# A change to a kernel

A Trainium2 kernel in Tile for eight cores. Each change is traced through the code before it is run; then its result is given, and at the end why.

## The inputs

From the reference program:

~~~python
kernel_name = 'mk_seq_preln_d2_jaxref_r8_e19150'
~~~

The reference program's inputs, by name, type and shape, before any split over the cores:

~~~text
L0_attn_x: bfloat16 [4, 1024, 128]
L0_attn_W_qkv: bfloat16 [384, 128]
L0_attn_W_out: bfloat16 [128, 128]
L0_ffn_w_freq_real: bfloat16 [128, 128]
L0_ffn_w_freq_imag: bfloat16 [128, 128]
L0_ffn_bias: bfloat16 [128]
L1_attn_Wq: bfloat16 [8, 8]
L1_attn_Wk: bfloat16 [8, 8]
L1_attn_Wv: bfloat16 [8, 8]
L1_attn_Wu: bfloat16 [128, 128]
L1_attn_bu: bfloat16 [128]
L1_ffn_wg1: bfloat16 [128, 32]
L1_ffn_bg1: bfloat16 [32]
L1_ffn_wg2: bfloat16 [32, 8]
L1_ffn_w_in: bfloat16 [8, 128, 256]
L1_ffn_w_out: bfloat16 [8, 256, 128]
~~~

## The kernel

This version passes the check below. Parts that the changes do not touch are left out, as marked.

~~~python
import ml_dtypes
import numpy as np
import concourse.bass as bass
from concourse import mybir
from concourse.libnrt import (
    PhysicalAddress,
    get_dma_mask_from_physical,
    logical_to_physical_core_id,
)
BF = mybir.dt.bfloat16
F32 = mybir.dt.float32
ACTF = mybir.ActivationFunctionType
ALU = mybir.AluOpType
AX = mybir.AxisListType
POOL = mybir.EngineType.Pool
EPS = 1e-5
NODE = 128
BIG = 3.3e38
SAFE = 1e30
def input_shard_spec():
    return {}
def _consts():
    p = np.arange(128)
    ident = np.eye(128, dtype=np.float32)
# ... lines 25 to 44 left out
def kernel(tc, ins, outs):
# ... lines 46 to 60 left out
    ):
        wide = tc.psum_pool(name="sps", bufs=3)
        sps = wide.__enter__()
        def keep(shape, dt, name):
            return kp.tile(shape, dt, name=name)
        xv = ins["L0_attn_x"].rearrange("b (m p two) d -> b two p m d", p=128, two=2)
        X = keep([128, 2, 4, 128], BF, "X")
# ... lines 68 to 70 left out
        def xload(src, m0, m1):
            side = par if src == 0 else 1 - par
            nc.sync.dma_start(
                out=X[:, src, m0:m1, :],
                in_=xv[bass.ds(bat, 1), bass.ds(side, 1), :, m0:m1, :].rearrange("b t p m d -> p (b t m) d"),
            )
# ... lines 77 to 110 left out
        ident = cb[:, 0:128]
# ... lines 112 to 118 left out
        G = [keep([128, 4, 2, 130 if m == 0 else 128], BF, f"G{m}") for m in range(4)]
        R = [keep([128, 128], BF, f"R{m}") for m in range(4)]
# ... lines 121 to 129 left out
        VP = [keep([128, 4, 4, 8, 2, 9], BF, f"VP{l}") for l in range(2)]
        PD = keep([128, 8, 384], BF, "PD")
        nc.gpsimd.memset(VP[0][:, 0].rearrange("p a b c d -> p (a b c d)"), 0.0)
        def v_ones(l, eng):
            for i in range(2):
                rows = slice(64 * i, 64 * i + 64)
                col = lambda k: VP[l][rows, :, :, :, k, 8].rearrange("p a b c -> p (a b c)")
                eng.memset(col(i), 1.0)
                eng.memset(col(1 - i), 0.0)
# ... lines 139 to 151 left out
        Mx = keep([128, 128], BF, "Mx")
        bd = keep([128, 3, 128], BF, "bd")
        KP = [[keep([128, 4, 2, 64], BF, f"KP{l}{m}") for m in range(4)] for l in range(2)]
        QM = [[keep([128, 8, 128], BF, f"QM{l}{m}") for m in range(4)] for l in range(2)]
        XT = [[keep([128, 4, 2, 32], BF, f"XT{l}{m}") for m in range(4)] for l in range(2)]
        XD = [[keep([128, 4, 2, 64], BF, f"XD{l}{m}") for m in range(4)] for l in range(2)]
        XS = [keep([128, 128], BF, f"XS{m}") for m in range(4)]
        XT3 = keep([128, 4, 128], BF, "XT3")
        OB = ops.tile([128, 512], F32, name="OB")
        O = OB[:, 0:288].rearrange("p (b h d) -> p b h d", b=2, h=16)
        X2 = [keep([128, 128], F32, f"x2b{m}") for m in range(4)]
        X3 = [keep([128, 128], F32, f"x3_{m}") for m in range(4)]
        GT = keep([128, 4, 8], F32, "GT")
        slow = [False]
        last_exp = [None]
        AUX = ops.tile([128, 512], F32, name="AUX")
        turn = [0]
        lane = [None]
        def view(ap, shape, dt):
            ap = ap[0 : shape[0], :]
            if dt == BF:
                ap = ap.bitcast(BF)
            ap = ap[:, 0 : int(np.prod(shape[1:]))]
            return ap if len(shape) == 2 else ap.rearrange("p (a b) -> p a b", b=shape[2])
        def ms1(shape, dt, name):
            if lane[0] is None:
                turn[0] ^= 1
            k = turn[0] if lane[0] is None else lane[0]
            return view(AUX[:, 256 + 128 * k : 384 + 128 * k], shape, dt)
        held = [False]
        def big(shape, dt, name):
            assert not held[0]
            held[0] = lane[0] is not None
            return view(AUX[:, 0:256], shape, dt)
        def give():
            held[0] = False
        def ln_stats(xs):
            n = len(xs)
            st = wp.tile([128, n, 6], F32, tag=f"st{n}", name="st")
            ag = wp.tile([128, n, 2], F32, tag=f"ag{n}", bufs=4, name="ag")
            for i, x in enumerate(xs):
                nc.vector.bn_stats(st[:, i, :], x)
            for i in range(n):
                nc.vector.bn_aggr(ag[:, i, :], st[:, i, :])
            ve = wp.tile([128, n], F32, tag=f"ve{n}", name="ve")
            nc.vector.tensor_scalar_add(ve[:], ag[:, :, 1], EPS)
            rs = wp.tile([128, n], F32, tag=f"rs{n}", bufs=4, name="rs")
            nc.gpsimd.tensor_tensor(rs[:], ve[:], nhalf[:, 0:n], ALU.pow)
            return ag, rs
        def ln_apply(xs, outs_, ag, rs):
            for i, (x, o) in enumerate(zip(xs, outs_)):
                nc.vector.tensor_scalar(
                    o, x, ag[:, i, 0:1], rs[:, i : i + 1], op0=ALU.subtract, op1=ALU.mult
                )
        def layernorm(xs, outs_):
            ln_apply(xs, outs_, *ln_stats(xs))
        def qk_mm(l, m, qp, kp_):
            xt = XT[l][m]
            wq, wk = [(wt if l == 0 else bd)[:, i, :] for i in range(2)]
            nc.tensor.matmul(
                qp.rearrange("p (a b) -> p a b", a=4), lhsT=wq, rhs=xt[:, :, 0, :], start=True, stop=True
            )
            nc.tensor.matmul(
                kp_, lhsT=wk, rhs=xt[:].rearrange("p a b c -> p (a b c)"), start=True, stop=True
            )
        def v_mm(l, m, tiles, pv):
            wv = (wt if l == 0 else bd)[:, 2, :]
            for k, i in enumerate(tiles):
                nc.tensor.matmul(
                    pv[:, k, :], lhsT=XD[l][m][:, i].rearrange("p a b -> p (a b)"), rhs=wv, start=True, stop=True
                )
        def x_dup(l, m):
            nc.gpsimd.tensor_copy(
                XD[l][m][:], XT[l][m][:].rearrange("p a s c -> p a (s c)").unsqueeze(2).broadcast_to([128, 4, 2, 64])
            )
        def q_copy(qp):
            qs = wp.tile([128, 128], BF, tag="qs", bufs=6, name="qs")
            nc.vector.tensor_copy(qs[:], qp)
            return qs
        def q_mask(l, m, qs, a, b, eng=None):
            (eng or nc.vector).tensor_tensor(
                QM[l][m][:, a:b, :], qs[:].unsqueeze(1).broadcast_to([128, b - a, 128]), hm[:, a:b, :], ALU.mult
            )
        def v_copy(l, m, i, pv):
            nc.vector.tensor_tensor(
                VP[l][:, m, i : i + 2, :, :, 0:8].rearrange("p a b c d -> p (a b) c d"),
                pv.rearrange("p a (b c d) -> p (a b) c d", c=2, d=8),
                halfm.unsqueeze(1).unsqueeze(3).broadcast_to([128, 16, 2, 8]), ALU.mult,
            )
        def k_copy(l, m, kk):
            nc.vector.tensor_tensor(
                KP[l][m][:], kk.rearrange("p (a c) -> p a c", a=4).unsqueeze(2).broadcast_to([128, 4, 2, 64]),
                oddm.unsqueeze(1).unsqueeze(3).broadcast_to([128, 4, 2, 64]), ALU.mult,
            )
        later = []
        def qkv(l, m, qk=None):
            mine = qk is None
            x_dup(l, m)
            if mine:
                while held[0]:
                    yield
                    yield
                qk = ms1([128, 128], F32, "qq"), big([128, 256], F32, "kk")
                qk_mm(l, m, *qk)
            yield
            qs = q_copy(qk[0])
            if (l, m) in ((0, 1), (1, 3)):
                q_mask(l, m, qs, 0, 4)
                q_mask(l, m, qs, 4, 8)
            else:
                for a in range(0, 8, 4):
                    later.append(((l, m), lambda a=a: q_mask(l, m, qs, a, a + 4, nc.gpsimd)))
            k_copy(l, m, qk[1])
            if mine:
                give()
            yield
            for i in range(0, 4, 2):
                while held[0]:
                    yield
                    yield
                pv = big([128, 2, 128], F32, "vv")
                v_mm(l, m, range(i, i + 2), pv)
                yield
                v_copy(l, m, i, pv)
                give()
                yield
        def x_norm(m, ag, rs, eng=None):
            xn = wp.tile([128, 2, 128], BF, tag="xn0", bufs=4, name="xn0")
            for s_ in range(2):
                (eng or nc.vector).tensor_scalar(
                    xn[:, s_, :], X[:, s_, m, :], ag[:, s_, 0:1], rs[:, s_ : s_ + 1], op0=ALU.subtract, op1=ALU.mult
                )
            return xn
        def x_transpose(tp, xn):
            for s in range(2):
                nc.tensor.transpose(tp[:, s, :], xn[:, s, :], ident)
        def x_copy(m, tp):
            nc.vector.tensor_copy(
                XT[0][m][:].rearrange("p a s c -> p s a c"), tp.rearrange("p s (a c) -> p s a c", a=4)
            )
# ... lines 292 to 295 left out
        def x_bn(m, s_):
            nc.vector.bn_stats(st0[:, m, s_, :], X[:, s_, m, :])
        def x_aggr(m):
            for s_ in range(2):
                nc.vector.bn_aggr(ag0[:, m, s_, :], st0[:, m, s_, :])
        def x_rstd(m0, m1):
            nc.vector.tensor_scalar_add(ve0[:, m0:m1, :], ag0[:, m0:m1, :, 1], EPS)
            for m in range(m0, m1):
                nc.gpsimd.tensor_tensor(rs0[:, m, :], ve0[:, m, :], nhalf[:, 0:2], ALU.pow)
        def prep0(m):
            xn = x_norm(m, ag0[:, m], rs0[:, m])
            yield
            tp = ms1([128, 2, 128], BF, "tpx")
            x_transpose(tp, xn)
            yield
            x_copy(m, tp)
            yield
            yield from qkv(0, m)
        def freq_weights():
            yield
            while held[0]:
                yield
                yield
            ab = big([128, 2, 128], F32, "ab")
            for i, terms in enumerate((((0, 0), (1, 1)), ((1, 0), (0, 2)))):
                n = 0
                for w_, c_ in terms:
                    for part_ in range(2):
                        nc.tensor.matmul(
                            ab[:, i, :], lhsT=wf[:, w_, :], rhs=cf[:, 2 * c_ + part_, :], start=n == 0, stop=n == 3
                        )
                        n += 1
            yield
            abs_ = keep([128, 2, 2, 128], BF, "abs_")
            nc.vector.tensor_copy(abs_[:, 0], ab)
            yield
            yield
            nc.vector.tensor_tensor(abs_[:, 1], ab, abs_[:, 0], ALU.subtract)
            give()
            yield
            yield
            yield
            mm = ms1([128, 128], F32, "mm")
            n = 0
            for i, c_ in ((0, 0), (1, 2)):
                for pa, pc in ((0, 0), (0, 1), (1, 0)):
                    nc.tensor.matmul(
                        mm, lhsT=abs_[:, pa, i, :], rhs=cf[:, 2 * c_ + pc, :], start=n == 0, stop=n == 5
                    )
                    n += 1
            yield
            nc.vector.tensor_scalar_mul(Mx[:], mm, 1.0 / 128)
            yield
        def bd_weights():
            t1s = keep([8, 3, 128], BF, "t1s")
            yield
            while held[0]:
                yield
                yield
            t = big([8, 2, 128], F32, "t1"), ms1([8, 1, 128], F32, "t1")
            for i in range(3):
                nc.tensor.matmul(t[i // 2][:, i % 2, :], lhsT=w8[:, i, :], rhs=rep8, start=True, stop=True)
            yield
            nc.vector.tensor_copy(t1s[:, 0:2, :], t[0])
            nc.vector.tensor_copy(t1s[:, 2:3, :], t[1])
            give()
            yield
            yield
            yield
            while held[0]:
                yield
                yield
            t = big([128, 2, 128], F32, "t2"), ms1([128, 1, 128], F32, "t2")
            for i in range(3):
                nc.tensor.matmul(t[i // 2][:, i % 2, :], lhsT=rep8, rhs=t1s[:, i, :], start=True, stop=True)
            yield
            for i in range(2):
                n = 2 - i
                nc.vector.tensor_tensor(
                    bd[:, 2 * i : 2 * i + n, :], t[i], blockm.unsqueeze(1).broadcast_to([128, n, 128]), ALU.mult
                )
            give()
            yield
        def transposed(src, dst):
            tp = ms1([128, 128], BF, "tp")
            nc.tensor.transpose(tp[:], src, ident)
            nc.vector.tensor_copy(dst, tp[:])
        def attn_out(o, w, res, dst, slot):
            r = wp.tile([128, 16], F32, tag="r", name="r")
            nc.vector.reciprocal(r[:], o[:, :, 8])
            on = wp.tile([128, 128], BF, tag="on", name="on")
            nc.vector.tensor_tensor(
                on[:].rearrange("p (h d) -> p h d", d=8), o[:, :, 0:8],
                r[:].unsqueeze(2).broadcast_to([128, 16, 8]), ALU.mult,
            )
            yield
            tp = ms1([128, 128], BF, "tp")
            nc.tensor.transpose(tp[:], on[:], ident)
            nc.vector.scalar_tensor_tensor(
                accs[:, slot, :], o[:, :, 8], 0.0, r[:], op0=ALU.max, op1=ALU.max
            )
            yield
            ont = wp.tile([128, 128], BF, tag="ont", name="ont")
            nc.vector.tensor_copy(ont[:], tp[:])
            yield
            pr = ms1([128, 128], F32, "pr")
            nc.tensor.matmul(pr[:], lhsT=ont[:], rhs=w, start=True, stop=True)
            yield
            nc.vector.tensor_tensor(dst, pr[:], res, ALU.add)
        def mid(m):
            x1 = wp.tile([128, 128], F32, tag="x1", name="x1")
            yield from attn_out(O[:, m % 2], wt[:, 3, :], X[:, 0, m, :], x1[:], m)
            ag, rs = ln_stats([x1[:]])
            x1b = wp.tile([128, 128], F32, tag="x1b", name="x1b")
            nc.gpsimd.tensor_tensor(x1b[:], x1[:], brow[:, 0, :], ALU.add)
            yield
            yield
            yield
            yield
            xn = wp.tile([128, 128], BF, tag="xn1", name="xn")
            ln_apply([x1[:]], [xn[:]], ag, rs)
            yield
            tp = ms1([128, 128], BF, "tp")
            nc.tensor.transpose(tp[:], xn[:], ident)
            yield
            xt = wp.tile([128, 128], BF, tag="xt1", name="xt")
            nc.vector.tensor_copy(xt[:], tp)
            yield
            pr = ms1([128, 128], F32, "pr")
            nc.tensor.matmul(pr[:], lhsT=xt[:], rhs=Mx[:], start=True, stop=True)
            yield
            x2 = wp.tile([128, 128], F32, tag="x2", name="x2")
            nc.vector.tensor_tensor(x2[:], pr[:], x1b[:], ALU.add)
            ag, rs = ln_stats([x2[:]])
            nc.gpsimd.tensor_tensor(X2[m][:], x2[:], brow[:, 1, :], ALU.add)
            yield
            yield
            yield
            yield
            xn2 = wp.tile([128, 128], BF, tag="xn1", name="xn2")
            ln_apply([x2[:]], [xn2[:]], ag, rs)
            yield
            tp = ms1([128, 128], BF, "tp")
            nc.tensor.transpose(tp[:], xn2[:], ident)
            yield
            nc.vector.tensor_copy(XS[m][:], tp[:])
            send(m, lambda r: R[m][:], XS[m][:], lambda r: r ^ 1)
            nc.gpsimd.tensor_copy(XT[1][m][:, :, 0, :], XS[m][:].rearrange("p (a c) -> p a c", a=4))
            for _ in range(6):
                yield
            nc.vector.tensor_copy(XT[1][m][:, :, 1, :], R[m][:].rearrange("p (a c) -> p a c", a=4))
            yield
            yield from qkv(1, m)
        def post(m):
            yield from attn_out(O[:, m % 2], wt[:, 4, :], X2[m][:], X3[m][:], 4 + m)
            ag, rs = ln_stats([X3[m][:]])
            yield
            yield
            yield
            yield
            xn = wp.tile([128, 128], BF, tag="xn1", name="xn")
            ln_apply([X3[m][:]], [xn[:]], ag, rs)
            yield
            tp = ms1([128, 128], BF, "tp")
            nc.tensor.transpose(tp[:], xn[:], ident)
            yield
            nc.vector.tensor_copy(XT3[:, m, :], tp[:])
            yield
        units = []
        for l in range(2):
            for m in range(4):
                for j in range(4 * m + 3):
                    units.append((l, m, j // 4, j % 4, max(0, j - 4 * m + 1)))
        NU = len(units)
        sp_of, p_of, sp_done = {}, {}, set()
        ready = {}
        gens = {}
        def scores(t):
            sp_done.add(t)
            l, m, mj, i, diag = units[t]
            g = gens.get((l, m))
            while g is not None and g not in over and g not in started:
                fill()
                part()
                part()
            while any(k == (l, m) for k, _ in later):
                later.pop(0)[1]()
            sp = sps.tile([128, 8, 128], F32, tag="sps", name="sp")
            if diag == 3:
                sp = sp[:].rearrange("p a b -> p (a b)")[:, 0:512].rearrange("p (a b) -> p a b", b=64)
                parts = [(0, 32, 32, 1, 0, 8), (32, 64, 96, 3, 0, 8)]
            elif diag == 2:
                parts = [(64 * c, 64 * c + 64, 64, 1 + c, 4 * k, 4 * k + 4) for k in range(2) for c in range(2)]
            else:
                parts = [(0, 128, 0, i, 4 * k, 4 * k + 4) for k in range(2)]
            for c0, c1, q0, i, a, b in parts:
                nc.tensor.matmul(
                    sp[:, a:b, c0:c1], lhsT=KP[l][mj][:, i].rearrange("p a b -> p (a b)"),
                    rhs=QM[l][m][:, a:b, q0 : q0 + c1 - c0], start=True, stop=True,
                )
            sp = sp if diag == 3 else sp[:]
            sp_of[t] = sp if diag < 2 else sp.rearrange("p a (b c) -> p a b c", b=2)
        def edge(diag):
            if diag == 2:
                return PD[:, :, 0:256].rearrange("p a (b c) -> p a b c", b=2)[:, :, :, 64:128]
            v = PD[:].rearrange("p a (b c) -> p a b c", c=32)
            return v[:, :, 1:12:10, :]
        def expo(t):
            l, m, mj, i, diag = units[t]
            scale = (8.0 if l == 0 else 128.0) ** -0.5
            if diag >= 2:
                p, dst = PD, edge(diag)
            else:
                p = pp.tile([128, 8, 128], BF, tag="p", name="p")
                dst = p[:]
            last_exp[0] = nc.scalar.activation(dst, sp_of.pop(t), ACTF.Exp, scale=scale)
            p_of[t] = p
        def masks(t):
            l, m, mj, i, diag = units[t]
            if diag == 0:
                return
            if diag == 3:
                v = edge(3)
                nc.vector.tensor_tensor(v, v, mk[:].unsqueeze(1).unsqueeze(1).broadcast_to([128, 8, 2, 32]), ALU.min)
            else:
                v = p_of[t][:, :, 0:32] if diag == 1 else PD[:, :, 192:224]
                nc.vector.tensor_tensor(v, v, mk[:].unsqueeze(1).broadcast_to([128, 8, 32]), ALU.min)
        def values(t):
            l, m, mj, i, diag = units[t]
            p = p_of.pop(t)
            wins = {2: ((128, 2),), 3: ((0, 1), (256, 3))}.get(diag, ((0, i),))
            for at, k in wins:
                for h in range(8):
                    nc.tensor.matmul(
                        O[:, m % 2, 2 * h : 2 * h + 2, :], lhsT=p[:, h, at : at + 128], rhs=VP[l][:, mj, k, h, :, :],
                        start=mj == 0 and i == 0 and h == 0 and diag < 2, stop=diag == 3 and k == 3 and h == 7,
                        skip_group_check=True,
                    )
            if diag == 3:
                ready[(l, m)] = True
        active = [None, None]
        started = set()
        over = []
        def fill():
            for i in range(2):
                if active[i] is None and queue and queue[0][0]():
                    active[i] = queue.pop(0)[1]
        def part():
            for i in range(2):
                if active[i] is not None:
                    lane[0] = i
                    try:
                        next(active[i])
                    except StopIteration:
                        over.append(active[i])
                        active[i] = None
            lane[0] = None
        def slot(t):
            if t < NU:
                expo(t)
            if t + 2 < NU and t + 2 not in sp_done:
                scores(t + 2)
            if 0 <= t - 1 < NU:
                masks(t - 1)
            fill()
            part()
            if later:
                later.pop(0)[1]()
            if 0 <= t - 2 < NU:
                values(t - 2)
            part()
        yes = lambda: True
        queue = []
        for m in range(2, 4):
            gens[(0, m)] = prep0(m)
        for m in range(4):
            gens[(1, m)] = mid(m)
        after = lambda l, m: (lambda: ready.get((l, m), False))
# ... lines 574 to 578 left out
        SPLIT = 4
        with tc.manual_schedule(engines=engines):
            T = [sps.tile([128, 2, 512], F32, tag="sps", name=f"T{i}") for i in range(3)]
# ... lines 582 to 584 left out
            def warm(n, cols=400):
                for _ in range(n):
                    nc.tensor.matmul(T[2][:, 1, 0:cols], lhsT=ident, rhs=cb[:, 0:cols], start=True, stop=True)
# ... lines 588 to 643 left out
            x_copy(1, tp1)
            gens[(0, 1)] = qkv(0, 1)
            next(gens[(0, 1)])
            scores(2)
            x_rstd(2, 4)
            next(gens[(0, 1)])
            lane[0] = None
            started.add(gens[(0, 1)])
            scores(3)
            lane[0] = 1
            active[1] = gens[(0, 1)]
            next(gens[(0, 1)])
            lane[0] = None
            for t in range(SPLIT):
                slot(t)
        with tc.collective(
            replica_groups=[list(range(8))],
            shared_outs=[t[:] for t in R + G],
            sems=9,
        ) as cc:
            def send(k, dst, src, to, local=False, last=()):
                sem = cc.sems[k]
                for arm in tc.SwitchCoreId([POOL], n=2 * NODE):
                    me = arm.logical % 8
                    base = arm.logical - me
                    phys = lambda r: logical_to_physical_core_id(base + r, arm.node_id_4, trn_type="TRN2")
                    target = to(me)
                    if target is not None:
                        pa = PhysicalAddress.from_phys(phys(target))
                        mask = get_dma_mask_from_physical(phys(me), phys(target))
                        cc.remote_dma(
                            dst(me), src, remote_sem=sem, pid=pa.pnc, routing_id=pa.rid, dma_engine_mask=mask,
                            local_sem=cc.sems[8] if local else None,
                        )
                        if last:
                            cc.wait_inc(
                                cc.sems[8], len(last) * mask.bit_count(), acquire_for_writing=list(last),
                                block_collective=True,
                            )
                    got = [r for r in range(8) if to(r) == me]
                    if got:
                        n = sum(get_dma_mask_from_physical(phys(r), phys(me)).bit_count() for r in got)
                        cc.wait_inc(sem, n, acquire=[dst(r) for r in got])
            bad = keep([128, 128], F32, "bad")
            bads = keep([128, 17], F32, "bads")
            def own_flag(first):
                n0, n1 = (0, 7) if first else (7, 8)
                dst = bad[:, 0:112] if first else bads[:, 0:16]
                nc.vector.tensor_scalar(
                    dst, accs[:, n0:n1, :].rearrange("p a b -> p (a b)"), SAFE, 1.0, op0=ALU.is_le, op1=ALU.subtract
                )
                if first:
                    nc.vector.tensor_reduce(bads[:, 16:17], bad[:, 0:112], AX.X, ALU.add)
            def own_count():
                with nc.allow_low_precision(reason="integer counts up to 128 are exact in bf16"):
                    nc.vector.tensor_reduce(G[0][:, 0, 0, 128:129], bads[:], AX.X, ALU.add)
            def all_flag():
                fs = wp.tile([128, 1], F32, tag="fl", name="fs")
                nc.vector.tensor_reduce(fs[:], G[0][:, :, :, 128].rearrange("p a b -> p (a b)"), AX.X, ALU.add)
                fb = wp.tile([128, 1], BF, tag="fb", name="fb")
                nc.vector.tensor_copy(fb[:], fs[:])
                pf = ms1([1, 1], F32, "pf")
                nc.tensor.matmul(pf[:], lhsT=fb[:], rhs=ones[:], start=True, stop=True)
                nc.vector.tensor_scalar(flag[:], pf[:], -0.5, None, op0=ALU.is_lt)
            def after_exp(inst):
                if slow[0]:
                    return
                tc.add_manual_dep(
                    inst.ins, last_exp[0].ins.name,
                    mybir.DependencyInfo(mybir.DependencyClass.NoSync, mybir.DependencyReason.DATA),
                    reason="tables",
                )
            def gates(m0, n, xt3, pg, pl):
                def small(name):
                    return wp.tile([128, n, 8], F32, tag=f"{name}{n}", name=name)
                lg, mx, z, th, den, ex, gm = [small(v) for v in ("lg", "mx", "z", "th", "den", "ex", "gm")]
                sm = wp.tile([128, n], F32, tag=f"sm{n}", name="sm")
                g1 = wp.tile([32 * n, 128], BF, tag=f"g1{n}", name="g1")
# ... lines 722 to 754 left out
            def gate_one(m, xt3, pg, pl):
                def small(name, w=8):
                    return wp.tile([128, w], F32, tag=f"{name}s", name=name)
                mx, th, den, ex, gm = [small(v) for v in ("mx", "th", "den", "ex", "gm")]
                neg, sm = small("neg", 1), small("sm", 1)
                g1 = wp.tile([32, 128], BF, tag="g1s", name="g1")
# ... lines 761 to 786 left out
            def tail():
                def steps(g, n):
                    for _ in range(n):
                        next(g)
                H = [sps.tile([128, 2, 512], F32, tag="sps", name=f"tail{i}") for i in range(3)]
# ... lines 792 to 795 left out
                def hidden(m, eg):
                    for k in range(8):
                        e, t = 4 * eg + k // 2, k % 2
                        nc.tensor.matmul(
                            place[m, eg][:, k // 4, 128 * (k % 4) : 128 * (k % 4) + 128],
                            lhsT=win[:, e, 128 * t : 128 * t + 128], rhs=XT3[:, m, :], start=True, stop=True,
                        )
                def gelu(m, eg):
                    hh[m, eg] = pp.tile([128, 8, 128], BF, tag="p", name="hh")
                    after_exp(
                        nc.scalar.activation(
                            hh[m, eg][:].rearrange("p a b -> p (a b)"), place[m, eg][:].rearrange("p a b -> p (a b)"), ACTF.Gelu
                        )
                    )
                def outs(m, eg, ks=range(4)):
                    po[m, eg] = ring[eg].rearrange("p (a b) -> p a b", a=4)
                    for k in ks:
                        for t in range(2):
                            nc.tensor.matmul(
                                (apart if (m, eg) == (3, 1) and k >= 1 else po[m, eg])[:, k, :],
                                lhsT=hh[m, eg][:, 2 * k + t, :], rhs=wout[:, 4 * eg + k, t, :],
                                start=t == 0, stop=t == 1, skip_group_check=True,
                            )
                def scaled(m, eg):
                    ww[m, eg] = wp.tile([128, 4, 128], BF, tag="wy", bufs=8, name="wy")
                    nc.vector.tensor_tensor(
                        ww[m, eg][:], po[m, eg],
                        GT[:, m, 4 * eg : 4 * eg + 4].unsqueeze(2).broadcast_to([128, 4, 128]), ALU.mult,
                    )
                def final(m):
                    return G[m][:, 0, 0, 0:128]
                def pool_sum(m):
                    a = wp.tile([128, 4, 128], BF, tag="pa", name="pa")
                    nc.vector.tensor_tensor(a[:], ww[m, 0][:], ww[m, 1][:], ALU.add)
                    b = wp.tile([128, 2, 128], BF, tag="pb", name="pb")
                    nc.gpsimd.tensor_tensor(b[:], a[:, 0:2, :], a[:, 2:4, :], ALU.add)
                    c = wp.tile([128, 128], F32, tag="pc", name="pc")
                    nc.gpsimd.tensor_tensor(c[:], b[:, 0, :], X3[m][:], ALU.add)
                    nc.gpsimd.tensor_tensor(final(m), b[:, 1, :], c[:], ALU.add)
                def total(m):
                    return H[0][:, 0, 0:128] if m == 3 else AUX[:, 0:128]
                def pe_sum(m, eg):
                    y = total(m)
                    for k in range(4):
                        nc.tensor.matmul(
                            y, lhsT=ident,
                            rhs=(ww[m, eg][:, k, :] if eg == 0 or m < 3 else ww[m, eg][1][:, k, :] if k < 3 else ww[m, eg][0][:, 0, :]),
                            start=eg == 0 and k == 0, stop=eg == 1 and k == 3, skip_group_check=True,
                        )
                def add(m):
                    y = total(m)
                    nc.vector.tensor_tensor(final(m), y, X3[m][:], ALU.add)
                def scaled_split(m, eg):
                    halves = [wp.tile([128, 1 + 2 * i, 128], BF, tag=f"wz{i}", bufs=1, name="wz") for i in range(2)]
                    for k in range(1, 4):
                        nc.scalar.activation(
                            halves[1][:, k - 1, :], apart[:, k, :], ACTF.Copy, scale=GT[:, m, 4 * eg + k : 4 * eg + k + 1]
                        )
                    nc.vector.tensor_scalar(
                        halves[0][:, 0, :], po[m, eg][:, 0, :], GT[:, m, 4 * eg : 4 * eg + 1], None, op0=ALU.mult
                    )
                    ww[m, eg] = halves
# ... lines 858 to 869 left out
                st = wp.tile([128, 6], F32, tag="st3", name="st3")
                ag = wp.tile([128, 2], F32, tag="ag3", name="ag3")
                ve = wp.tile([128, 1], F32, tag="ve3", name="ve3")
                rs = wp.tile([128, 1], F32, tag="rs3", name="rs3")
                p3 = attn_out(O[:, 1], wt[:, 4, :], X2[3][:], X3[3][:], 7)
                next(p3)
                steps(g012, 2)
                next(p3)
                steps(g012, 1)
                next(p3)
                steps(g012, 1)
                outs(0, 0, range(2))
# ... lines 882 to 904 left out
                xn = wp.tile([128, 128], BF, tag="xn1", name="xn3")
# ... lines 906 to 953 left out
            def moe(sps, m, xt3, x3, last):
                po = None
                for eg in range(2):
                    hp = sps.tile([128, 8, 128], F32, tag="sps", name="hp")
# ... lines 958 to 960 left out
                    hh = pp.tile([128, 8, 128], BF, tag="p", name="hh")
                    after_exp(nc.scalar.activation(hh[:], hp[:], ACTF.Gelu))
                    if po is None:
                        po = sps.tile([128, 8, 128], F32, tag="sps", name="po")
# ... lines 965 to 970 left out
                    w = wp.tile([128, 4, 128], BF, tag="wy", bufs=8, name="wy")
# ... lines 972 to 994 left out
            def recompute():
# ... lines 996 to 998 left out
                BM = keep([128, 1920], BF, "BM")
                XI = keep([128, 8, 128], BF, "XI")
                XB = keep([128, 8, 128], F32, "XB")
                QS = keep([128, 8, 128], BF, "QS")
                KS = keep([128, 8, 128], BF, "KS")
                VS = keep([128, 8, 128], BF, "VS")
                S = keep([128, 1024], F32, "S")
                P = keep([128, 8, 128], BF, "P")
                PT = keep([128, 8, 128], BF, "PT")
                ON = keep([128, 128], BF, "ON")
                nc.sync.dma_start(out=BM[:], in_=bm_d[:, :])
                with tc.For_i(0, 4, 1) as b:
# ... lines 1011 to 1015 left out
                    for l in range(2):
                        wq, wk, wv = [(wt if l == 0 else bd)[:, i, :] for i in range(3)]
                        scale = (8.0 if l == 0 else 128.0) ** -0.5
                        with tc.For_i(0, 8, 1) as c:
                            at = (slice(None), bass.ds(c, 1), slice(None))
                            xn = wp.tile([128, 128], BF, tag="xn1", name="sxn")
                            layernorm([XB[at].rearrange("p a d -> p (a d)")], [xn[:]])
                            xt = wp.tile([128, 128], BF, tag="xt1", name="sxt")
                            transposed(xn[:], xt[:])
                            kq = sps.tile([128, 3, 128], F32, tag="sps", name="skq")
# ... lines 1026 to 1030 left out
                        with tc.For_i(0, 8, 1) as c:
                            at = (slice(None), bass.ds(c, 1), slice(None))
                            with tc.For_i(0, 16, 1) as h:
                                qm = wp.tile([128, 128], BF, tag="sqm", name="sqm")
# ... lines 1035 to 1038 left out
                                sp = sps.tile([128, 1024], F32, tag="sps", name="ssp")
# ... lines 1040 to 1045 left out
                                mx = wp.tile([128, 1], F32, tag="smx", name="smx")
                                nc.vector.tensor_reduce(mx[:], S[:], AX.X, ALU.max)
                                nc.vector.tensor_scalar_mul(mx[:], mx[:], -scale)
                                den = wp.tile([128, 1], F32, tag="sden", name="sden")
# ... lines 1050 to 1052 left out
                                tp = sps.tile([128, 8, 128], BF, tag="sps", name="stp")
# ... lines 1054 to 1064 left out
                            ont = wp.tile([128, 128], BF, tag="ont", name="sont")
# ... lines 1066 to 1068 left out
                            x = wp.tile([128, 128], F32, tag="x2", name="sx")
# ... lines 1070 to 1072 left out
                            xn = wp.tile([128, 128], BF, tag="xn1", name="sxn")
                            layernorm([x[:]], [xn[:]])
                            xt = wp.tile([128, 128], BF, tag="xt1", name="sxt")
# ... lines 1076 to 1081 left out
                            else:
# ... lines 1083 to 1085 left out
                                y = wp.tile([128, 128], BF, tag="sy", name="sy")
# ... lines 1087 to 1094 left out
            with tc.manual_schedule(engines=engines):
# ... lines 1096 to 1099 left out
                while any(active) or queue:
                    fill()
                    part()
                    part()
                tail()
        unsafe = nc.values_load(flag[0:1, 0:1], min_val=0, max_val=1)
        with tc.If(unsafe == 1, preferred_fallthrough_block=False):
            recompute()
~~~

## The check

Each version is built for the chip and then run in the instruction-level simulator with its race detector on. The run must end, and the outputs must be finite and agree with the reference within bounds. A version can fail by a data race, a semaphore race, a deadlock, NaN or inf, wrong values, a read of memory that it has not written, or a refusal by the build. The simulator fills memory that was never written with NaN and refuses most reads of bytes that still belong to an earlier tile. Tile gives a tile its slot at its first write; tiles of one tag take their slots in the order in which the code first writes them, while other ready work may be reordered; a deadlock over slots is found when the kernel is built. The race detector takes semaphore waits and drains, with what follows from them, as order. Queue order serves between TensorE's matmuls and transposes, except in the row-tile case below; on another engine it does not order a compute instruction's write after an earlier compute instruction's read, whatever the distance. It also counts as data races, when nothing orders them, two engines on one PSUM bank and 32-partition quadrant, reads included; two matmuls from different row tiles of one tiling mode into one bank and quadrant; and two Pool instructions in which different Q7 cores both read or both write the same 16 partitions, the cores being counted from each operand's start partition. A wait on an engine's compute instruction covers its earlier compute instructions. Most reads of SBUF or PSUM bytes last written under another tensor's name are refused, padding included.

## Change 1, to the kernel above

~~~diff
--- before.py
+++ after.py
@@ -205,6 +205,11 @@
                 )
         def layernorm(xs, outs_):
             ln_apply(xs, outs_, *ln_stats(xs))
+        def on_dve(ns, aux=False, ob=False, pool=0):
+            return dict(on="D", ns=ns, aux=aux, ob=ob, pool=pool, big=False, dup=False, needs=None)
+        def on_pe(ns, big=False, dup=False, pool=0, needs=None):
+            return dict(on="P", ns=ns, aux=True, ob=False, pool=pool, big=big, dup=dup, needs=needs)
+        done, o_read = set(), set()
         def qk_mm(l, m, qp, kp_):
             xt = XT[l][m]
             wq, wk = [(wt if l == 0 else bd)[:, i, :] for i in range(2)]
@@ -244,37 +249,29 @@
                 oddm.unsqueeze(1).unsqueeze(3).broadcast_to([128, 4, 2, 64]), ALU.mult,
             )
         later = []
-        def qkv(l, m, qk=None):
-            mine = qk is None
+        def qkv(l, m):
+            yield on_pe(200, big=True, pool=600, needs="bd" if l else None)
             x_dup(l, m)
-            if mine:
-                while held[0]:
-                    yield
-                    yield
-                qk = ms1([128, 128], F32, "qq"), big([128, 256], F32, "kk")
-                qk_mm(l, m, *qk)
-            yield
+            qk = ms1([128, 128], F32, "qq"), big([128, 256], F32, "kk")
+            qk_mm(l, m, *qk)
+            dve = (l, m) in ((0, 1), (1, 3))
+            yield on_dve(1470 if dve else 800, aux=True)
             qs = q_copy(qk[0])
-            if (l, m) in ((0, 1), (1, 3)):
+            if dve:
                 q_mask(l, m, qs, 0, 4)
                 q_mask(l, m, qs, 4, 8)
             else:
-                for a in range(0, 8, 4):
-                    later.append(((l, m), lambda a=a: q_mask(l, m, qs, a, a + 4, nc.gpsimd)))
+                for a in range(0, 8, 2):
+                    later.append(((l, m), lambda a=a: q_mask(l, m, qs, a, a + 2, nc.gpsimd)))
             k_copy(l, m, qk[1])
-            if mine:
-                give()
-            yield
+            give()
             for i in range(0, 4, 2):
-                while held[0]:
-                    yield
-                    yield
+                yield on_pe(132, big=True, dup=True)
                 pv = big([128, 2, 128], F32, "vv")
                 v_mm(l, m, range(i, i + 2), pv)
-                yield
+                yield on_dve(335, aux=True)
                 v_copy(l, m, i, pv)
                 give()
-                yield
         def x_norm(m, ag, rs, eng=None):
             xn = wp.tile([128, 2, 128], BF, tag="xn0", bufs=4, name="xn0")
             for s_ in range(2):
@@ -303,19 +300,16 @@
             for m in range(m0, m1):
                 nc.gpsimd.tensor_tensor(rs0[:, m, :], ve0[:, m, :], nhalf[:, 0:2], ALU.pow)
         def prep0(m):
+            yield on_dve(446)
             xn = x_norm(m, ag0[:, m], rs0[:, m])
-            yield
+            yield on_pe(132)
             tp = ms1([128, 2, 128], BF, "tpx")
             x_transpose(tp, xn)
-            yield
+            yield on_dve(200, aux=True)
             x_copy(m, tp)
-            yield
             yield from qkv(0, m)
         def freq_weights():
-            yield
-            while held[0]:
-                yield
-                yield
+            yield on_pe(530, big=True)
             ab = big([128, 2, 128], F32, "ab")
             for i, terms in enumerate((((0, 0), (1, 1)), ((1, 0), (0, 2)))):
                 n = 0
@@ -325,16 +319,13 @@
                             ab[:, i, :], lhsT=wf[:, w_, :], rhs=cf[:, 2 * c_ + part_, :], start=n == 0, stop=n == 3
                         )
                         n += 1
-            yield
+            yield on_dve(335, aux=True)
             abs_ = keep([128, 2, 2, 128], BF, "abs_")
             nc.vector.tensor_copy(abs_[:, 0], ab)
-            yield
-            yield
+            yield on_dve(335, aux=True)
             nc.vector.tensor_tensor(abs_[:, 1], ab, abs_[:, 0], ALU.subtract)
             give()
-            yield
-            yield
-            yield
+            yield on_pe(400)
             mm = ms1([128, 128], F32, "mm")
             n = 0
             for i, c_ in ((0, 0), (1, 2)):
@@ -343,44 +334,37 @@
                         mm, lhsT=abs_[:, pa, i, :], rhs=cf[:, 2 * c_ + pc, :], start=n == 0, stop=n == 5
                     )
                     n += 1
-            yield
+            yield on_dve(200, aux=True)
             nc.vector.tensor_scalar_mul(Mx[:], mm, 1.0 / 128)
-            yield
+            done.add("Mx")
         def bd_weights():
             t1s = keep([8, 3, 128], BF, "t1s")
-            yield
-            while held[0]:
-                yield
-                yield
+            yield on_pe(200, big=True)
             t = big([8, 2, 128], F32, "t1"), ms1([8, 1, 128], F32, "t1")
             for i in range(3):
                 nc.tensor.matmul(t[i // 2][:, i % 2, :], lhsT=w8[:, i, :], rhs=rep8, start=True, stop=True)
-            yield
+            yield on_dve(535, aux=True)
             nc.vector.tensor_copy(t1s[:, 0:2, :], t[0])
             nc.vector.tensor_copy(t1s[:, 2:3, :], t[1])
             give()
-            yield
-            yield
-            yield
-            while held[0]:
-                yield
-                yield
+            yield on_pe(200, big=True)
             t = big([128, 2, 128], F32, "t2"), ms1([128, 1, 128], F32, "t2")
             for i in range(3):
                 nc.tensor.matmul(t[i // 2][:, i % 2, :], lhsT=rep8, rhs=t1s[:, i, :], start=True, stop=True)
-            yield
+            yield on_dve(535, aux=True)
             for i in range(2):
                 n = 2 - i
                 nc.vector.tensor_tensor(
                     bd[:, 2 * i : 2 * i + n, :], t[i], blockm.unsqueeze(1).broadcast_to([128, n, 128]), ALU.mult
                 )
             give()
-            yield
+            done.add("bd")
         def transposed(src, dst):
             tp = ms1([128, 128], BF, "tp")
             nc.tensor.transpose(tp[:], src, ident)
             nc.vector.tensor_copy(dst, tp[:])
         def attn_out(o, w, res, dst, slot):
+            yield on_dve(460, ob=True)
             r = wp.tile([128, 16], F32, tag="r", name="r")
             nc.vector.reciprocal(r[:], o[:, :, 8])
             on = wp.tile([128, 128], BF, tag="on", name="on")
@@ -388,19 +372,20 @@
                 on[:].rearrange("p (h d) -> p h d", d=8), o[:, :, 0:8],
                 r[:].unsqueeze(2).broadcast_to([128, 16, 8]), ALU.mult,
             )
-            yield
-            tp = ms1([128, 128], BF, "tp")
-            nc.tensor.transpose(tp[:], on[:], ident)
             nc.vector.scalar_tensor_tensor(
                 accs[:, slot, :], o[:, :, 8], 0.0, r[:], op0=ALU.max, op1=ALU.max
             )
-            yield
+            o_read.add(divmod(slot, 4))
+            yield on_pe(66)
+            tp = ms1([128, 128], BF, "tp")
+            nc.tensor.transpose(tp[:], on[:], ident)
+            yield on_dve(131, aux=True)
             ont = wp.tile([128, 128], BF, tag="ont", name="ont")
             nc.vector.tensor_copy(ont[:], tp[:])
-            yield
+            yield on_pe(66)
             pr = ms1([128, 128], F32, "pr")
             nc.tensor.matmul(pr[:], lhsT=ont[:], rhs=w, start=True, stop=True)
-            yield
+            yield on_dve(700 if slot < 7 else 200, aux=True, pool=550)
             nc.vector.tensor_tensor(dst, pr[:], res, ALU.add)
         def mid(m):
             x1 = wp.tile([128, 128], F32, tag="x1", name="x1")
@@ -408,59 +393,47 @@
             ag, rs = ln_stats([x1[:]])
             x1b = wp.tile([128, 128], F32, tag="x1b", name="x1b")
             nc.gpsimd.tensor_tensor(x1b[:], x1[:], brow[:, 0, :], ALU.add)
-            yield
-            yield
-            yield
-            yield
+            yield on_dve(256)
             xn = wp.tile([128, 128], BF, tag="xn1", name="xn")
             ln_apply([x1[:]], [xn[:]], ag, rs)
-            yield
+            yield on_pe(66)
             tp = ms1([128, 128], BF, "tp")
             nc.tensor.transpose(tp[:], xn[:], ident)
-            yield
+            yield on_dve(131, aux=True)
             xt = wp.tile([128, 128], BF, tag="xt1", name="xt")
             nc.vector.tensor_copy(xt[:], tp)
-            yield
+            yield on_pe(66, needs="Mx")
             pr = ms1([128, 128], F32, "pr")
             nc.tensor.matmul(pr[:], lhsT=xt[:], rhs=Mx[:], start=True, stop=True)
-            yield
+            yield on_dve(700, aux=True, pool=550)
             x2 = wp.tile([128, 128], F32, tag="x2", name="x2")
             nc.vector.tensor_tensor(x2[:], pr[:], x1b[:], ALU.add)
             ag, rs = ln_stats([x2[:]])
             nc.gpsimd.tensor_tensor(X2[m][:], x2[:], brow[:, 1, :], ALU.add)
-            yield
-            yield
-            yield
-            yield
+            yield on_dve(256)
             xn2 = wp.tile([128, 128], BF, tag="xn1", name="xn2")
             ln_apply([x2[:]], [xn2[:]], ag, rs)
-            yield
+            yield on_pe(66)
             tp = ms1([128, 128], BF, "tp")
             nc.tensor.transpose(tp[:], xn2[:], ident)
-            yield
+            yield on_dve(131, aux=True, pool=2800)
             nc.vector.tensor_copy(XS[m][:], tp[:])
             send(m, lambda r: R[m][:], XS[m][:], lambda r: r ^ 1)
             nc.gpsimd.tensor_copy(XT[1][m][:, :, 0, :], XS[m][:].rearrange("p (a c) -> p a c", a=4))
-            for _ in range(6):
-                yield
+            yield on_dve(130)
             nc.vector.tensor_copy(XT[1][m][:, :, 1, :], R[m][:].rearrange("p (a c) -> p a c", a=4))
-            yield
             yield from qkv(1, m)
         def post(m):
             yield from attn_out(O[:, m % 2], wt[:, 4, :], X2[m][:], X3[m][:], 4 + m)
             ag, rs = ln_stats([X3[m][:]])
-            yield
-            yield
-            yield
-            yield
+            yield on_dve(256)
             xn = wp.tile([128, 128], BF, tag="xn1", name="xn")
             ln_apply([X3[m][:]], [xn[:]], ag, rs)
-            yield
+            yield on_pe(66)
             tp = ms1([128, 128], BF, "tp")
             nc.tensor.transpose(tp[:], xn[:], ident)
-            yield
+            yield on_dve(131, aux=True)
             nc.vector.tensor_copy(XT3[:, m, :], tp[:])
-            yield
         units = []
         for l in range(2):
             for m in range(4):
@@ -476,8 +449,7 @@
             g = gens.get((l, m))
             while g is not None and g not in over and g not in started:
                 fill()
-                part()
-                part()
+                force()
             while any(k == (l, m) for k, _ in later):
                 later.pop(0)[1]()
             sp = sps.tile([128, 8, 128], F32, tag="sps", name="sp")
@@ -523,6 +495,10 @@
         def values(t):
             l, m, mj, i, diag = units[t]
             p = p_of.pop(t)
+            before = (l, m - 2) if m >= 2 else (l - 1, m + 2)
+            while before[0] >= 0 and before not in o_read:
+                fill()
+                force()
             wins = {2: ((128, 2),), 3: ((0, 1), (256, 3))}.get(diag, ((0, i),))
             for at, k in wins:
                 for h in range(8):
@@ -536,34 +512,109 @@
         active = [None, None]
         started = set()
         over = []
+        step_of, at = {}, {}
+        clk = dict(P=2250.0, D=2500.0, G=2400.0)
+        aux_r, aux_w, ob_r = [0.0], [0.0], [0.0]
+        e_end, s_end, m_end = {}, {}, {}
+        length = lambda t: 478.0 if units[t][4] == 3 else 904.0
+        def take(g, i, now):
+            active[i] = g
+            at[g] = now
+            if g not in step_of:
+                step_of[g] = next(g)
         def fill():
             for i in range(2):
                 if active[i] is None and queue and queue[0][0]():
-                    active[i] = queue.pop(0)[1]
-        def part():
+                    take(queue.pop(0)[1], i, clk["P"] + 190)
+        def begin(i):
+            g = active[i]
+            w = step_of[g]
+            start = max(clk[w["on"]], at[g])
+            if w["aux"]:
+                start = max(start, aux_r[0] + 170 if w["on"] == "P" else aux_w[0] + 190)
+            if w["dup"]:
+                start = max(start, clk["G"] + 100)
+            return start
+        def step(i):
+            g = active[i]
+            w = step_of[g]
+            end = begin(i) + w["ns"]
+            clk[w["on"]] = end
+            if w["on"] == "P":
+                aux_w[0] = end
+                at[g] = end + 190
+                if w["pool"]:
+                    clk["G"] = max(clk["G"], end - w["ns"]) + w["pool"]
+            else:
+                if w["aux"]:
+                    aux_r[0] = end
+                if w["ob"]:
+                    ob_r[0] = end
+                at[g] = end + 170
+                if w["pool"] > 2000:
+                    at[g] += w["pool"]
+                elif w["pool"]:
+                    clk["G"] = max(clk["G"], end + 100) + w["pool"]
+                    at[g] = clk["G"] + 100
+                    clk["G"] += 380
+            lane[0] = i
+            try:
+                step_of[g] = next(g)
+            except StopIteration:
+                over.append(g)
+                active[i] = None
+            lane[0] = None
+        def blocked(i):
+            if active[i] is None:
+                return True
+            w = step_of[active[i]]
+            return (w["big"] and held[0]) or (w["needs"] is not None and w["needs"] not in done)
+        def force():
             for i in range(2):
-                if active[i] is not None:
-                    lane[0] = i
-                    try:
-                        next(active[i])
-                    except StopIteration:
-                        over.append(active[i])
-                        active[i] = None
-            lane[0] = None
+                if not blocked(i):
+                    step(i)
+        def run(t, last):
+            end = e_end.get(t, max(clk.values()))
+            while True:
+                fill()
+                ok = []
+                for i in range(2):
+                    if blocked(i):
+                        continue
+                    w = step_of[active[i]]
+                    start = begin(i)
+                    if w["on"] == "D":
+                        good = start <= end
+                    else:
+                        free = max(clk["P"], end + 170) if last else clk["P"]
+                        good = start <= free + 60 and start + w["ns"] <= end + 850
+                    if good:
+                        ok.append((start, i))
+                if not ok:
+                    return
+                step(min(ok)[1])
         def slot(t):
             if t < NU:
                 expo(t)
+                e_end[t] = max(e_end.get(t - 1, 0.0), s_end.get(t, 0.0) + 200) + length(t)
             if t + 2 < NU and t + 2 not in sp_done:
                 scores(t + 2)
+                clk["P"] = max(clk["P"], e_end[t - 1] + 170) + 530
+                s_end[t + 2] = clk["P"]
             if 0 <= t - 1 < NU:
                 masks(t - 1)
-            fill()
-            part()
-            if later:
-                later.pop(0)[1]()
+                if units[t - 1][4]:
+                    clk["D"] = max(clk["D"], e_end[t - 1] + 150) + (335 if units[t - 1][4] == 3 else 200)
+                    m_end[t - 1] = clk["D"]
+            run(t, False)
             if 0 <= t - 2 < NU:
                 values(t - 2)
-            part()
+                start = max(clk["P"], ob_r[0] + 170, m_end.get(t - 2, e_end[t - 2]) + 170)
+                clk["P"] = start + (370 if units[t - 2][4] == 3 else 185)
+            run(t, True)
+            while later and clk["G"] <= e_end.get(t, clk["G"]):
+                later.pop(0)[1]()
+                clk["G"] = max(clk["G"], clk["D"]) + 600
         yes = lambda: True
         queue = []
         for m in range(2, 4):
@@ -644,16 +695,15 @@
             x_copy(1, tp1)
             gens[(0, 1)] = qkv(0, 1)
             next(gens[(0, 1)])
+            next(gens[(0, 1)])
             scores(2)
             x_rstd(2, 4)
-            next(gens[(0, 1)])
+            step_of[gens[(0, 1)]] = next(gens[(0, 1)])
             lane[0] = None
             started.add(gens[(0, 1)])
             scores(3)
-            lane[0] = 1
-            active[1] = gens[(0, 1)]
-            next(gens[(0, 1)])
-            lane[0] = None
+            s_end[2], s_end[3] = 800.0, 2250.0
+            take(gens[(0, 1)], 1, 2700.0)
             for t in range(SPLIT):
                 slot(t)
         with tc.collective(
@@ -872,6 +922,7 @@
                 ve = wp.tile([128, 1], F32, tag="ve3", name="ve3")
                 rs = wp.tile([128, 1], F32, tag="rs3", name="rs3")
                 p3 = attn_out(O[:, 1], wt[:, 4, :], X2[3][:], X3[3][:], 7)
+                next(p3)
                 next(p3)
                 steps(g012, 2)
                 next(p3)
@@ -1099,8 +1150,7 @@
                         own_flag(True)
                 while any(active) or queue:
                     fill()
-                    part()
-                    part()
+                    force()
                 tail()
         unsafe = nc.values_load(flag[0:1, 0:1], min_val=0, max_val=1)
         with tc.If(unsafe == 1, preferred_fallthrough_block=False):
~~~

### Trace

1. The hunks in order.
   - New descriptors `on_dve`/`on_pe`, and the sets `done` and `o_read`.
   - `qkv` loses its `qk` argument. `x_dup` moves after a first yield, and masks go in pieces of 2 head pairs to `later`.
   - `prep0`, `freq_weights` and `bd_weights` yield descriptors (AUX bank, `held`), and `done.add` marks Mx and bd.
   - `attn_out` gains one leading yield, moves the `accs` write before the transpose and adds to `o_read`.
   - `mid` and `post` yield descriptors.
   - `scores` uses `force`. `values` gains a wait loop for O.
   - A clock model (`take`, `begin`, `step`, `blocked`, `force`, `run`) replaces `part`, and `slot` is rewritten.
   - The prelude starts `gens[(0, 1)]` with one more `next`, the tail gives `p3` one more `next`, and the last loop uses `force`.

2. What the clocks do. They only choose the order in which the code emits instructions. No shape, address, dtype or semaphore count changes. Tile derives its waits from the emitted order, so the questions are whether a reader is emitted before its writer, whether AUX or O is overwritten too early, whether a Python loop or lookup fails, and whether pool slots can form a cycle.

3. AUX `big`, columns 0:256. Can two generators hold it at once? Each `big(...)` follows a yield with `big=True`, and `blocked` returns true while `held[0]`; both `run` and `force` test it. The holder's next steps are `on_dve` with `needs=None`, so it always proceeds to `give()`. For `freq_weights`, `held` stays up over two DVE steps, and `give()` follows the subtraction. No spin arises there.

4. AUX `ms1`. `step` sets `lane[0] = i` around `next(g)`, so lane 0 has columns 256:384 and lane 1 384:512, one generator each. Each view is read in the DVE step right after its PE step, before that lane's next `ms1`. `take` calls `next(g)` with no lane set. Before the first yield `mid` runs only `wp.tile`, `bd_weights` only `keep`, and the others nothing, so no `ms1` is drawn without a lane. Accumulation groups (4 matmuls of `ab`, 6 of `mm`) sit inside one step, so no other `start=True` in the bank splits them.

5. Prelude. The first `next` yields a descriptor, the second runs `x_dup` and `qk_mm`, and after `scores(2)` and `x_rstd` the third runs `q_copy`, both masks, `k_copy` and `give()`. Its yielded descriptor is stored in `step_of`. `scores(3)` is unit (0,1,0,0,0); QM and KP for m=1 are already emitted and the generator is in `started`. `take` finds `g` in `step_of` and does not advance it. Whether unseen prelude lines call `qkv` with the dropped argument cannot be seen.

6. VP for (0,1), the only started generator. Units 0-2 are m=0 and 3-9 are m=1, with mj=1 first at t=7, whose `values` comes in slot 9. Slot 8 calls `scores(10)`, which forces `prep0(2)` until it is over. `qkv(0,1)` has four steps left at most, `prep0(2)` nine. In `force`, lane 0 taking `big` gives it back the next round and lane 1 takes it in that same round, so lane 1 ends first even with no help from `run`. For every other (l, m), `scores` loops until the generator is in `over`, which is after both `v_copy` calls.

7. Masks. `later` now gets a = 0, 2, 4, 6, covering head pairs 0:8. `while any(k == (l, m) ...)` empties them before the score matmuls. Could `qs` with `bufs=6` form a cycle? The seventh-oldest qs belongs to a unit whose masks have already been emitted, since mid(3) can only start after (0,3) is complete. At most about five are pending.

8. O reuse. `values` for (0,2) waits for (0,0) in `o_read`; (0,3) for (0,1); (1,0) gives `(l - 1, m + 2)` = (0,2); (1,1) gives (0,3); (1,2) and (1,3) wait for (1,0) and (1,1). `divmod(slot, 4)` gives (0,m) for mid and (1,m) for post, added after all three reads of `o`. For l=0, m<2 the first index is -1 and the loop ends at once. Can the loop spin? ready[(0,0)] is set in slot 4, long before slot 12, where unit 10 is consumed, and earlier queue entries need nothing from O. The queue order stands in left-out lines; `needs="Mx"`/`"bd"` ends provided those generators are queued no later than a lane's reach, which the old emission order (Mx written before it is read) also required.

9. Model lookups. `e_end[t - 1]` is first used at t=2, because 2 and 3 are in `sp_done` after the prelude. `m_end.get(t - 2, e_end[t - 2])` starts at t=2. For t >= NU `e_end.get` has a default; the `later` loop would then pop until empty. `run` takes a step or returns on every trip. The local `at` in `values` does not hide the dictionary used by `take` and `begin`.

10. `send` is bound after the first block. Could `mid` reach it in slots 0-3? `ready[(0,0)]` is set by `values(2)` in slot 4, and SPLIT is 4, so no. Across cores, each send is emitted before its own wait, one semaphore per m, in the same order on every core, so no core waits on an unsent transfer.

11. Tail. `attn_out` has five yields instead of four. The two leading `next(p3)` calls reach the yield after `accs`, and the later calls line up with transpose, copy and matmul as before. `accs[:, 7]` is written earlier than before. `own_flag(True)` reads slots 0-6; its condition is left out. post(2) becomes ready in slot 58 of 72, and `run(t, True)` may now take it in that same slot.

12. Slots in `wp`. There are two lanes, so at most two live tiles of x1, x1b, x2, xn1 and r. The default depth is not printed, though `bufs=1` is written out explicitly for `wz`. The moved `accs` instruction takes one PSUM input `o` and SBUF `r`, and is legal on the Vector engine: the Trainium skill's PSUM page allows one tensor input from PSUM. PE and Vector share the AUX bank, and Tile's waits order same-bank pairs.

13. Weighing. No printed line emits a reader before its writer. The riskiest access is the overwrite of `O[:, m % 2]` by `values`, closed by `before not in o_read`; next is VP, closed by the `over` test in `scores`. What remains is unseen: the queue order, the `own_flag(True)` trip and other `qkv` callers. The forecast is that the version passes.

Verdict before the run: it passes the check (chance of passing: 80 in 100).

### Result

The version passed the check.

## Why change 1 passed

A near version read memory that it had not written, or went out of bounds:

~~~text
concourse.bass_interp.WorkerFailure: Worker process crashed during simulation: 1 (exit code 1), 2 (exit code 1), 3 (exit code 1), 4 (exit code 1), 5 (exit code 1), 6 (exit code 1), 7 (exit code 1), 8 (exit code 1)
Worker 1 raised RuntimeError: Attempt to read data for sbuf tensor Mx_200 (id: 41) accessed memory that's uninitialized
(The other workers' errors are in this exception's `raised`, and on stderr.)
~~~

From that version to this one (the hunks that bear on the fault; 5 others are left out):

~~~diff
--- before.py
+++ after.py
@@ -207,7 +207,8 @@
             ln_apply(xs, outs_, *ln_stats(xs))
         def on_dve(ns, aux=False, ob=False, pool=0):
-            return dict(on="D", ns=ns, aux=aux, ob=ob, pool=pool, big=False, dup=False)
-        def on_pe(ns, big=False, dup=False, pool=0):
-            return dict(on="P", ns=ns, aux=True, ob=False, pool=pool, big=big, dup=dup)
+            return dict(on="D", ns=ns, aux=aux, ob=ob, pool=pool, big=False, dup=False, needs=None)
+        def on_pe(ns, big=False, dup=False, pool=0, needs=None):
+            return dict(on="P", ns=ns, aux=True, ob=False, pool=pool, big=big, dup=dup, needs=needs)
+        done, o_read = set(), set()
         def qk_mm(l, m, qp, kp_):
             xt = XT[l][m]
@@ -336,4 +337,5 @@
             yield on_dve(200, aux=True)
             nc.vector.tensor_scalar_mul(Mx[:], mm, 1.0 / 128)
+            done.add("Mx")
         def bd_weights():
             t1s = keep([8, 3, 128], BF, "t1s")
@@ -399,5 +403,5 @@
             xt = wp.tile([128, 128], BF, tag="xt1", name="xt")
             nc.vector.tensor_copy(xt[:], tp)
-            yield on_pe(66)
+            yield on_pe(66, needs="Mx")
             pr = ms1([128, 128], F32, "pr")
             nc.tensor.matmul(pr[:], lhsT=xt[:], rhs=Mx[:], start=True, stop=True)
@@ -558,5 +566,8 @@
             lane[0] = None
         def blocked(i):
-            return active[i] is None or (step_of[active[i]]["big"] and held[0])
+            if active[i] is None:
+                return True
+            w = step_of[active[i]]
+            return (w["big"] and held[0]) or (w["needs"] is not None and w["needs"] not in done)
         def force():
             for i in range(2):
~~~

The change replaces lockstep advancing of two generators by `run`, which steps whichever lane the clock model favours: `step(min(ok)[1])`. Emission order therefore depends on estimated times. The easiest thing to break is an input that one lane makes and the other lane reads.

`Mx` is such an input. `freq_weights` writes it in its last step, `nc.vector.tensor_scalar_mul(Mx[:], mm, 1.0 / 128)`, and `mid` reads it with `rhs=Mx[:]`. Tile can only order a read after a write already emitted, so a read emitted first meets memory never written.

This version closes that: `done.add("Mx")` follows the write, the `mid` step carries `needs="Mx"`, and `blocked` refuses it until then, in both `run` and `force`.

The near version lacked all three, and every worker crashed; Worker 1 names `sbuf tensor Mx_200`, "uninitialized". The reader is likely the `mid` matmul, the only printed reader of `Mx`. Five other hunks of the near diff are left out; of the printed ones, only the `needs` gate refuses the early read, and it does so on every schedule. Before change 1, `part` advanced both lanes one step per call, which together with the queue order (left out) put the write first.

The deciding rule comes from the message and the code.

On a chip. No chip run of this version is shown, and a pass in the simulator leaves that open.

The trace in hindsight. Step 8 comes nearest, but treats `needs="Mx"` only as a possible endless wait; step 13 ranks O and VP as the riskiest and never names the `Mx` read.

Step 9 is false: "`e_end[t - 1]` is first used at t=2". Unit 0 has diag 1, so slot 1 already reads `e_end[0]` after `masks(0)`; slot 0 had set it. Step 6 claims too much in "For every other (l, m)": no printed line gives (0,0) a `gens` entry, and without one `scores` does not loop there; the copies of its values into VP are not printed. Step 2's "No shape, address" is too broad for the change as a whole: a deferred `q_mask` now covers 2 head pairs instead of 4, and the order decides which lane, and so which AUX columns, a generator gets.

Steps 5, 7, 8, 11 and 12 rest partly on left-out lines or guesses: other `qkv` callers, queue order, the `own_flag(True)` condition, later tail calls and default pool depth. The pass settles these for the simulator.

To carry over. When generators that share work go from lockstep to model-driven stepping, list each tensor that one lane writes and another reads, and check that a gate tested by every stepping path holds the reader until the write has been emitted.
